# Earlier start of the seven-product scheme, part-way through the second block of rows: operand slots, weight-sum order, conversion schedules and the hand-over on the tensor engine

A Trainium2 kernel in raw Bass, reviewed for correctness before it was run.

## The reference

~~~python
import numpy as np
import jax
import jax.numpy as jnp
def _softmax(x, axis=-1):
    return jax.nn.softmax(x, axis=axis)
def _gelu(x):
    return jax.nn.gelu(x, approximate=True)
def _silu(x):
    return jax.nn.silu(x)
def _sigmoid(x):
    return jax.nn.sigmoid(x)
def _layernorm(x, axis=-1, eps=1e-05):
    m = jnp.mean(x, axis=axis, keepdims=True)
    v = jnp.var(x, axis=axis, keepdims=True)
    return (x - m) / jnp.sqrt(v + eps)
def _scatter_add(tgt, idx, src, axis=0):
    return tgt.at[idx].add(src)
def _segment_sum(src, seg, n):
    return jax.ops.segment_sum(src, seg, n)
kernel_name = 'mk_cond_seq_d1_seqx_r2_8b4419'
def setup_inputs(seed: int=0):
    np.random.seed(seed)
    _w = jnp.asarray
    def _rec_inputs():
        import jax
        import jax.numpy as jnp
        _rk = jax.random.key(seed)
        x = -0.0003929 + 0.9999 * jax.random.normal(jax.random.fold_in(_rk, 1), (4, 1024, 512), jnp.float32)
        _lenS = 1024 - jax.random.randint(jax.random.fold_in(_rk, 7), (4,), 0, max(1, 1024 // 4) + 1, jnp.int32)
        _lenS2 = 1024 - jax.random.randint(jax.random.fold_in(_rk, 8), (4,), 0, max(1, 1024 // 4) + 1, jnp.int32)
        cond_256 = -0.0209273 + 1.04763 * jax.random.normal(jax.random.fold_in(_rk, 11), (4, 128), jnp.float32)
        return (x, cond_256)
    x, cond_256 = _rec_inputs()
    def _L0_cond_setup():
        import jax, jax.numpy as jnp
        import numpy as np
        EPS = 1e-06
        def act_quant(x):
            scale = 127.0 / jnp.clip(jnp.max(jnp.abs(x), axis=-1, keepdims=True), 1e-05, None)
            return jnp.clip(jnp.round(x * scale), -128.0, 127.0) / scale
        def weight_quant(w):
            scale = 1.0 / jnp.clip(jnp.mean(jnp.abs(w)), 1e-05, None)
            return jnp.clip(jnp.round(w * scale), -1.0, 1.0) / scale
        key = jax.random.key(seed)
        k0, k1, k2, k3, k4 = jax.random.split(key, 5)
        B, S, D, FF, C = (4, 2048, 512, 2048, 128)
        return {'x': jax.random.normal(k0, (B, S, D), jnp.float32), 'cond': jax.random.normal(k1, (B, C), jnp.float32), 'norm_w': jax.random.normal(k2, (D, C), jnp.float32) * 0.02, 'up_w': jax.random.normal(k3, (2 * FF, D), jnp.float32) * 0.02, 'down_w': jax.random.normal(k4, (D, FF), jnp.float32) * 0.02}
    _L0_cond_all = _L0_cond_setup()
    _L0_cond_in = {k: v for k, v in _L0_cond_all.items() if k in ('norm_w', 'up_w', 'down_w')}
    del _L0_cond_all
    return {'x': x, 'cond_256': cond_256, 'L0_cond_norm_w': _L0_cond_in['norm_w'], 'L0_cond_up_w': _L0_cond_in['up_w'], 'L0_cond_down_w': _L0_cond_in['down_w']}
def reference(x, cond_256, L0_cond_norm_w, L0_cond_up_w, L0_cond_down_w):
    import jax
    import jax.numpy as jnp
    def _L0_cond_ref(x, cond, norm_w, up_w, down_w):
        import jax, jax.numpy as jnp
        import numpy as np
        EPS = 1e-06
        def act_quant(x):
            scale = 127.0 / jnp.clip(jnp.max(jnp.abs(x), axis=-1, keepdims=True), 1e-05, None)
            return jnp.clip(jnp.round(x * scale), -128.0, 127.0) / scale
        def weight_quant(w):
            scale = 1.0 / jnp.clip(jnp.mean(jnp.abs(w)), 1e-05, None)
            return jnp.clip(jnp.round(w * scale), -1.0, 1.0) / scale
        scale = cond @ norm_w.T + 1.0
        ms = jnp.mean(x * x, axis=-1, keepdims=True)
        h = x * (scale[:, None, :] * jax.lax.rsqrt(ms + EPS))
        u = h @ up_w.T
        val, gate = jnp.split(u, 2, axis=-1)
        h = val * jax.nn.gelu(gate, approximate=False)
        hq = h + jax.lax.stop_gradient(act_quant(h) - h)
        wq = down_w + jax.lax.stop_gradient(weight_quant(down_w) - down_w)
        y = hq @ wq.T
        return y + x
    x = _L0_cond_ref(x, cond_256, L0_cond_norm_w, L0_cond_up_w, L0_cond_down_w)
    return x
_drawn_inputs = setup_inputs
def setup_inputs(seed=0):
    import zlib
    import numpy as np
    out = dict(_drawn_inputs(seed))
    spreads = {}
    factors = {}
    for name, (base, spread) in spreads.items():
        noise = np.random.default_rng([zlib.crc32(name.encode()), seed]).standard_normal(out[name].shape)
        drawn = base * np.exp(spread * noise) if base else spread * noise
        out[name] = jnp.asarray(drawn.astype(out[name].dtype))
    for name, factor in factors.items():
        out[name] = (out[name] * factor).astype(out[name].dtype)
    return out
~~~

## The kernel before

This version passed the check below.

Parts that the change does not touch are left out, as marked.

~~~python
import math
from contextlib import ExitStack
import concourse.bass as bass
from concourse import mybir
P = 128
Q = 32
ALU = mybir.AluOpType
ACT = mybir.ActivationFunctionType
F32 = mybir.dt.float32
I32 = mybir.dt.int32
FP16 = mybir.dt.float16
BF16 = mybir.dt.bfloat16
FP8 = mybir.dt.float8e4
AX = mybir.AxisListType
ROUND = 1.5 * 2.0 ** 23
EXPONENT = 0x7F800000
RSQRT_SEED = 0x5F3759DF
W_TOP = 2.0 ** 14
X_TOP = 2.0 ** 8
EPS = 1e-6
QMAX = 127.0
STEP16 = 2.0 ** -24
CLIP = 1e-5
# ... lines 24 to 26 left out
NOP = 7
# ... lines 28 to 36 left out
):
    T, D = x_rows.shape
    NB, _, cols = x_cols.shape
    C, B = cond_t.shape
    J = up_t.shape[0]
    KT = D // P
    TB = T // NB
    HB = TB // 2
    TT = TB // P
    WJ = 2 * KT * P
    WO = NOP * 2 * P
    WA = 4 * 2 * P
    WS = 4 * 2 * P
    WL = WA + WS
    PAD = 2 * P
    XO = NOP * 2 * HB
    PER_B = NB // B
    DC = WJ // D
    ND = J // DC
    NJ = NB * J
    LS = 4
    RS = 4
    NV = 3
    NG = 2
    assert C == P and TB == 512 and D == 512 and cols == KT * TB and J == 16 and WJ == DC * D and NB == 8
    x_rows = x_rows.rearrange("(b p i) d -> b p (i d)", p=P, i=TT)
    out = out.rearrange("(b p i) d -> b p (i d)", p=P, i=TT)
    SUM_AT = (20, 21, 22, 23, 24, 25, 26, 27, 28, 30, 31, 32, 33, 36, 37, 38)
    SUM_PLACE = (2, 3, 0, 1) * 4
    SUM_AHEAD = (2, 2, 1) + (2,) * 10 + (4, 4, 4)
    def sum_user(k):
        return max((i for i in range(k) if SUM_PLACE[i] == SUM_PLACE[k]), default=None)
    def in_seven(n):
        return n >= 2 * J
    def sevens(n):
        return n - 2 * J
    def made(c):
        if c < 2:
            return (XB11, XB12, XB21, XB22)
        return (XB11, XT1, XT2, XT3, XB21, XB22, XN4)
    def made_before(c):
        return sum(len(made(k)) for k in range(c))
    def made_at(c, k):
        return made_before(c) + made(c).index(k) + 1
    Q_ORDER = [*range(2, J), 0, 1]
    Q_AT = {j: k for k, j in enumerate(Q_ORDER)}
    Q_FIRST = 3
    Q_COUNT = (2,) * 8
    D_AT = 10
    LOAD_DOWN_AT = (10, 10, 11, 11, 11, 12, 12, 14, 15, 16, 17, 17, 18, 18, 18, 19)
    LOW_DOWN_AT = (12, 13, 14, 15, 15, 16, 16, 16, 17, 17, 18, 18, 18, 19, 19, 20)
    NR = 7
    RS_DRAM = 4
    V_FIRST = 2
    NORM_AT = (3, 4, 6, 7)
    T_AT = {XT1: 5, XT2: 8, XT3: 11, XN4: 11}
    HIGH_AT = {XB11: 5, XT1: 6, XT2: 9, XT3: 12, XB21: 12, XB22: 12, XN4: 12}
    LOW_AT = {XB11: 9, XT1: 10, XT2: 12, XT3: 13, XB21: 15, XB22: 15, XN4: 15}
    HIGH_EARLY = {XB11: 2, XT1: 2, XT2: 2, XT3: 2, XB21: 3, XB22: 3, XN4: 3}
    def h_home(b, j):
        return J + j if j < 2 and b % 2 == 1 else j
    D_SEVEN = range(2, NB - 1)
    D_START = 11
    HD = D // 2
    NK = J // 2
    K_ORDER = [*range(1, NK), 0]
    PAIR = ((0, 2), (1, 3))
    def d_index(b):
# ... lines 105 to 114 left out
    with ExitStack() as ctx:
        def sb(name, shape, dt):
            return ctx.enter_context(nc.sbuf_tensor(name, shape, dt))
        def sem(name):
            return ctx.enter_context(nc.semaphore(name))
        rs_dram = nc.dram_tensor("rs_dram", [NB, P * TT], F32, kind="Internal").ap()
        lo_dram = nc.dram_tensor("w_lo_dram", [J, P, WL], FP16, kind="Internal").ap()
# ... lines 122 to 188 left out
        ps_v = ctx.enter_context(nc.psum_tensor("ps_v", [P, NV, TB], F32))
        ps_g = ctx.enter_context(nc.psum_tensor("ps_g", [P, NG, TB], F32))
        ps_y = ctx.enter_context(nc.psum_tensor("ps_y", [P, 2, TB], F32))
        ps_m = ctx.enter_context(nc.psum_tensor("ps_m", [P, TB], F32))
# ... lines 193 to 274 left out
        RS_STEPS = 11
        PEAK_STEPS = 11
# ... lines 277 to 294 left out
        def operand(k):
            return {
                XB11: xt[:, 0:2, 0:HB],
                XB12: xt[:, 0:2, HB:TB],
                XT1: ta[:],
                XT2: tb[:],
                XT3: xt[:, 0:2, HB:TB],
                XB21: xt[:, 2:4, 0:HB],
                XB22: xt[:, 2:4, HB:TB],
                XN4: ta[:],
            }[k]
        def x_part(parts, c, k):
            if c < 2:
                at = (c % 2) * XO + (0 if k in (XB11, XB12) else 2) * TB
                half = 0 if k in (XB11, XB21) else HB
                return parts[:, at:at + 2 * TB].rearrange("p (a n) -> p a n", a=2)[:, :, half:half + HB]
            at = ((c % 2) * NOP + k) * 2 * HB
            return parts[:, at:at + 2 * HB].rearrange("p (a n) -> p a n", a=2)
        def wb(j):
            return PAD + j * WO
        def sum_raw(k):
            place = SUM_PLACE[k]
            if place < 2:
                return sums[:, place * WS:(place + 1) * WS].rearrange("p (a n) -> p a n", a=2)
            half = dw_room[:, J * D // 2:].bitcast(F32)
            return half[:, (place - 2) * WS:(place - 1) * WS].rearrange("p (a n) -> p a n", a=2)
        def sum_loads(k):
            return sum(1 for i in range(k + 1) if SUM_PLACE[i] == SUM_PLACE[k])
        def sum_tile(k):
            return xs[:, k % 2, :].bitcast(FP16)
        def sum_store(k):
            return sum_stored[k % 2], 16 * (k // 2 + 1)
        block = ctx.enter_context(nc.Block())
        @block.sync
        def _(sp):
            def load_up(j):
                if j >= RS:
                    sp.wait_ge(w_ready, j - RS + 1)
                sp.dma_start(raw[j % RS], up_t[j]).then_inc(up_loaded[j % RS], 16)
            def store_lo(j):
                sp.wait_ge(w_ready, j + 1)
                sp.dma_start(lo_dram[j][:, 0:WA], w_lo[:, (j % LS) * WL:(j % LS) * WL + WA]).then_inc(lo_stored[j % LS], 16)
            def load_sum(k):
                user = sum_user(k)
                if user is not None:
                    sp.wait_ge(ws_ready, user + 1)
                elif SUM_PLACE[k] < 2:
                    sp.wait_ge(dw_ready, J)
                else:
                    sp.wait_ge(d_summed, ND)
                sp.dma_start(sum_raw(k), up_t[k].rearrange("p (a n) -> p a n", a=2)).then_inc(sum_loaded[SUM_PLACE[k]], 16)
            def store_sum(k):
                stored, _ = sum_store(k)
                sp.wait_ge(ws_ready, k + 1)
                sp.dma_start(lo_dram[k][:, WA:WL], sum_tile(k)).then_inc(stored, 16)
            def load_lo(n):
                j = n % J
                sp.wait_ge(val_ready, n - LS + 1)
                at = (n % LS) * WL
                if n < 3 * J:
                    sp.wait_ge(lo_stored[j % LS], 16 * (j // LS + 1))
                if in_seven(n):
                    if n < 3 * J:
                        stored, count = sum_store(j)
                        sp.wait_ge(stored, count)
                    sp.dma_start(w_lo[:, at + PAD:at + WL], lo_dram[j][:, PAD:WL]).then_inc(lo_loaded[n % LS], 16)
                else:
                    sp.dma_start(w_lo[:, at:at + WA], lo_dram[j][:, 0:WA]).then_inc(lo_loaded[n % LS], 16)
            def load_xt(c):
                if c >= 1:
                    sp.wait_ge(x_lo_ready, made_before(c) - (1 if c >= 3 else 0))
                sp.dma_start(xt[:].rearrange("p k n -> p (k n)"), x_cols[c]).then_inc(xt_loaded, 16)
            def load_xs(c, i):
                t = xs_tile(c, i)
                if t >= 2:
                    sp.wait_ge(sumsq_ready, TT + t + 1)
                if c > RS_DRAM and i < 2:
                    sp.wait_ge(xn_ready, c * KT)
                if c == 4 and i < 2:
                    stored, count = sum_store(J - 2 + t % 2)
                    sp.wait_ge(stored, count)
                sp.dma_start(xs[:, t % 2, :], x_rows[c][:, i * D:(i + 1) * D]).then_inc(xs_loaded[t % 2], 16)
            def store_rs(c):
# ... lines 378 to 419 left out
            for half in range(2):
                sp.dma_start(xs_first[:, half * 2 * D:(half + 1) * 2 * D],
                             x_rows[0][:, half * 2 * D:(half + 1) * 2 * D]).then_inc(xs_first_loaded[half], 16)
            load_up(0)
            load_xt(0)
# ... lines 425 to 428 left out
            for n in range(NJ):
# ... lines 430 to 482 left out
                if b == NB - 1 and j in (4, 5, 6):
                    if j == 4:
                        sp.wait_ge(x_lo_ready, made_before(NB))
                        sp.wait_ge(scale_rows, NB - 1)
                    load_late(2 * (j - 4))
# ... lines 488 to 492 left out
            for half in range(2):
                sp.wait_ge(y_done, NB * TT + half)
                sp.dma_start(out[NB - 1][:, (TT - 1) * D + half * D // 2:(TT - 1) * D + (half + 1) * D // 2],
                             res_late[5][:, half * D // 2:(half + 1) * D // 2]).then_inc(late_stored, 16)
            for k in range(2):
                sp.wait_ge(y_stored[k], (NB * TT - 6) // 2 * 16)
            sp.wait_ge(late_stored, 7 * 16)
        @block.tensor
        def _(pe):
            met = set()
            def product(n, op, xop, bank, half, start=False):
                b, j = divmod(n, J)
                if (b, xop) not in met:
                    met.add((b, xop))
                    pe.wait_ge(x_hi_ready, made_at(b, xop))
                    pe.wait_ge(x_lo_ready, made_at(b, xop))
                to = bank[:, half * HB:(half + 1) * HB]
                for kt in range(2):
# ... lines 511 to 517 left out
            def plain(n, op, xops, bank, start=False):
                b, j = divmod(n, J)
                for xop in xops:
                    if (b, xop) not in met:
                        met.add((b, xop))
                        pe.wait_ge(x_hi_ready, made_at(b, xop))
                        pe.wait_ge(x_lo_ready, made_at(b, xop))
                for kt in range(2):
                    wh = wb(j) + (op * 2 + kt) * P
# ... lines 527 to 533 left out
            def direct_first(n):
# ... lines 535 to 547 left out
                else:
# ... lines 549 to 552 left out
                    product(n, OA11, XB12, ps_g[:, n % NG, :], 1)
            def direct_second(n):
                if n >= 1:
                    plain(n, OA12, (XB21, XB22), ps_g[:, n % NG, :]).then_inc(gate_ready, 1)
                    plain(n, OA22, (XB21, XB22), ps_v[:, n % NV, :]).then_inc(val_ready, 1)
                else:
                    product(n, OA12, XB21, ps_g[:, n % NG, :], 0)
                    product(n, OA22, XB21, ps_v[:, n % NV, :], 0)
                    product(n, OA12, XB22, ps_g[:, n % NG, :], 1).then_inc(gate_ready, 1)
                    product(n, OA22, XB22, ps_v[:, n % NV, :], 1).then_inc(val_ready, 1)
            def first_pair(n):
                pe.wait_ge(lo_loaded[n % LS], 16 * ((n - J) // LS + 1))
                if n < 3 * J:
                    pe.wait_ge(ws_ready, n % J + 1)
                if n >= NV:
                    pe.wait_ge(h_ready, n - NV + 1)
                bank = ps_v[:, n % NV, :]
                product(n, OA11, XB11, bank, 0, start=True)
                product(n, OS1, XT1, bank, 1).then_inc(pair_ready, 1)
            def second(n):
                pe.wait_ge(pair_copied, 2 * (sevens(n) + 1))
                product(n, OS2, XT2, ps_v[:, n % NV, :], 0).then_inc(u2_ready, 1)
            def third(n):
                pe.wait_ge(g_seeded, sevens(n) + 1)
                product(n, OS3, XT3, ps_v[:, n % NV, :], 0).then_inc(u3_ready, 1)
            def gates(n):
                bank = ps_g[:, n % NG, :]
                product(n, OA12, XB21, bank, 0)
                product(n, OS4, XB22, bank, 1).then_inc(gate_ready, 1)
            def fourth(n):
                pe.wait_ge(v2_ready, sevens(n) + 1)
                product(n, OA22, XN4, ps_v[:, n % NV, :], 0).then_inc(val_ready, 1)
            def turn(k, column):
                return pe.transpose(ps_y[:, 1, k * P:(k + 1) * P], column.to_broadcast([P, P]), ident[:])
            def turn_peak(j):
# ... lines 588 to 590 left out
                pe.matmul(ps_y[:, 1, (j % 2) * P:(j % 2 + 1) * P], peak_top[:, j % 2:j % 2 + 1].to_broadcast([P, P]),
                          ident_top, start=True, stop=True).then_inc(w_rows, 1)
            def keep_busy(count):
                for _ in range(count):
                    pe.matmul(ps_v[:, 2, 0:P], ident_top, ident_top, start=True, stop=True)
# ... lines 596 to 604 left out
            def turn_max(b):
                pe.wait_ge(h_max_ready, (b + 1) * J)
                pe.wait_ge(xn_ready, min(b + 3, RS_DRAM) * KT)
                pe.wait_ge(q_ready, b * J)
                for i in range(TT):
                    last = pe.transpose(ps_m[:, i * P:(i + 1) * P], h_max[:, i * P:(i + 1) * P], ident[:])
                last.then_inc(max_rows, 1)
            def spread_scale(b):
# ... lines 613 to 615 left out
                last.then_inc(scale_rows, 1)
            def down(b, i, part=range(J)):
                r = y_row(b, i)
                if i == 0:
# ... lines 620 to 629 left out
            def d_product(to, left, right, start=False):
# ... lines 631 to 633 left out
                return last
            def d_low(half):
                return ps_y[:, 0, half * HD:(half + 1) * HD]
            def d_high(half):
                return ps_y[:, 1, half * HD:(half + 1) * HD]
            def d_pair(b, p):
# ... lines 640 to 682 left out
            for n in range(NJ + 1):
                b, j = divmod(n, J)
                seven, seven_before = n < NJ and in_seven(n), n >= 1 and in_seven(n - 1)
                if seven:
                    first_pair(n)
                elif n < NJ:
                    direct_first(n)
                if seven_before:
                    third(n - 1)
                    gates(n - 1)
                if n == 2 * J:
                    down(b - 2, 0)
                for c, p in d_chunk(n, 1):
                    d_second(c, p)
                for c, p in d_chunk(n, 2):
                    d_third(c, p)
                for c, p in d_chunk(n, 3):
                    d_fourth(c, p)
                if seven:
                    second(n)
                if seven_before:
                    fourth(n - 1)
                if n < NJ and not seven:
                    direct_second(n)
                if b == 0 and j + 2 < J:
                    turn_peak(j + 2)
                if n == NJ:
                    break
                if n == D_AT:
                    pe.wait_ge(d_sum_ready, 1)
                    pe.transpose(ps_y[:, 0, 0:P], d_sum[:].to_broadcast([P, P]), ident[:]).then_inc(d_rows, 1)
                for c in range(1, RS_DRAM):
                    if n == spread_rs_at(c):
                        spread_rs(c)
                for c, p in d_chunk(n, 0):
                    d_pair(c, p)
                for c, p in d_chunk(n, 2):
                    d_gates(c, p)
                if b >= 2 and b - 2 not in D_SEVEN and j < 3:
                    down(b - 2, j + 1)
                if 1 <= b and j == 2 and not by_vector(b - 1):
                    spread_scale(b - 1)
                if b >= 1 and b - 1 not in D_SEVEN and j == J - 1 and n + 1 != 2 * J:
                    down(b - 1, 0)
                if 1 <= b and j == 1 and not by_vector(b - 1):
                    turn_max(b - 1)
            down(NB - 2, 2)
            turn_max(NB - 1)
            down(NB - 2, 3, range(NK))
            spread_scale(NB - 1)
            down(NB - 2, 3, range(NK, J))
            banks = [ps_v[:, 0, :], ps_v[:, 1, :], ps_v[:, 2, :], ps_g[:, 0, 0:D // 2], ps_g[:, 1, 0:D // 2]]
            def last_down(j, i):
# ... lines 736 to 750 left out
        def _(act):
            def copies(n):
                act.wait_ge(pair_ready, sevens(n) + 1)
                act.wait_ge(g_ready, n - NG + 1)
                act.copy(ps_g[:, n % NG, 0:HB], ps_v[:, n % NV, 0:HB]).then_inc(pair_copied, 1)
                if sevens(n) >= 2:
                    act.wait_ge(v2_ready, sevens(n) - 1)
                act.copy(p5[:, sevens(n) % 2, :], ps_v[:, n % NV, HB:TB]).then_inc(pair_copied, 1)
            def d_copies(b, p):
                act.wait_ge(dp_ready, 2 * d_index(b) + p + 1)
                act.copy(ps_y[:, 1, 0:HD], ps_y[:, 0, 0:HD]).then_inc(dp_copied, 1)
                act.copy(d_copy[p], ps_y[:, 0, HD:D]).then_inc(dp_copied, 1)
            def gelu(n):
# ... lines 764 to 768 left out
                act.activation(g[:, n % 3, :], ps_g[:, n % NG, :], ACT.Gelu,
                               scale=w_unscale[:, n % J:n % J + 1]).then_inc(g_ready, 1)
            def absolute(n):
                b, j = divmod(n, J)
                at = h_home(b, j) * TB
                act.wait_ge(h_ready, n + 1)
                act.activation(g[:, n % 3, :], h[:, at:at + TB], ACT.Abs).then_inc(h_abs_ready, 1)
            def square(c, i):
                if i == 0 and c >= 1:
# ... lines 778 to 794 left out
                act.wait_ge(rs_loaded, 16 * (c - RS_DRAM + 1))
                act.copy(xs[:, 1, :].rearrange("p (i q) -> p i q", i=TT),
                         xs[:, 0, :].rearrange("p (q i) -> p i q", i=TT)).then_inc(rs_rows, 1)
            def high(c, k):
                if k in (XB11, XB12):
                    act.wait_ge(xn_ready, c * KT + 2)
                elif k in (XB21, XB22):
                    act.wait_ge(xn_ready, c * KT + 4)
                else:
                    act.wait_ge(t_ready, (c - 2) * 4 + {XT1: 1, XT2: 2, XT3: 3, XN4: 4}[k])
                if c >= 2:
                    act.wait_ge(val_ready, (c - 1) * J)
                act.copy(x_part(x_hi, c, k), operand(k)).then_inc(x_hi_ready, 1)
            def weight_bound(j):
                act.wait_ge(up_loaded[j % RS], (j // RS + 1) * 16)
                if j >= 2:
                    act.wait_ge(w_clamped, j - 1)
                act.activation(w_hi[:, wb(j) - PAD:wb(j) - PAD + WA].bitcast(BF16), raw[j % RS], ACT.Abs,
                               accum_out=peak[:, j % 2:j % 2 + 1]).then_inc(w_peak, 1)
            def weight_high(j):
                act.wait_ge(w_scaled, j + 1)
                act.activation(w_hi[:, wb(j) - PAD:wb(j) - PAD + WA], raw[j % RS], ACT.Copy,
                               scale=w_scale[:, j:j + 1]).then_inc(w_hi_ready, 1)
            def sum_high(k):
                act.wait_ge(s_step, 4 * (k + 1))
                act.wait_ge(val_ready, J + min(k + 2, J))
                act.activation(w_hi[:, wb(k) + WA - PAD:wb(k) + WO].rearrange("p (a n) -> p a n", a=2), sum_raw(k), ACT.Copy,
                               scale=w_scale[:, k:k + 1]).then_inc(ws_hi_ready, 1)
            def sum_down(k):
                act.wait_ge(down_sum_loaded[k % 4], (k // 4 + 1) * 16)
                if k >= 2:
                    act.wait_ge(d_summed, k - 1)
                act.activation(res[:, k % 2, :].bitcast(BF16), down_sum_raw[k % 4], ACT.Abs,
                               accum_out=d_sums[:, k:k + 1]).then_inc(d_summed, 1)
            def low_down(k):
                act.wait_ge(d_pass, 2 * k + 2)
                act.activation(dw[:, k * D:(k + 1) * D], down_raw[k % NR], ACT.Copy, bias=-ROUND,
                               saturate=False).then_inc(dw_ready, 1)
            square(0, 0)
# ... lines 834 to 842 left out
            for n in range(NJ + 2):
# ... lines 844 to 851 left out
                    if j + 2 < J:
                        weight_bound(j + 2)
                    if n >= 1:
                        gelu(n - 1)
                if n >= 2:
                    absolute(n - 2)
                if 1 <= n < NJ + 1 and b >= 1:
                    gelu(n - 1)
                if b == 0:
                    if j == 9:
                        high(1, XB11)
                        high(1, XB12)
                    if j == 10:
                        high(1, XB21)
                        high(1, XB22)
                for k in range(J):
                    if n == SUM_AT[k]:
                        sum_high(k)
                if 1 <= b < NB - 1:
                    for k in made(b + 1):
                        if j == (HIGH_EARLY if b < 3 else HIGH_AT)[k]:
                            high(b + 1, k)
                for c in range(1, NB):
                    for i in range(TT):
# ... lines 876 to 886 left out
        def _(pool):
# ... lines 888 to 893 left out
            def sum_weights(k):
                a21, a22, a11, a12 = [sum_raw(k)[:, i // 2, (i % 2) * 2 * P:(i % 2 + 1) * 2 * P] for i in range(4)]
                pool.wait_ge(sum_loaded[SUM_PLACE[k]], sum_loads(k) * 16)
                pool.tensor_tensor(a22, a21, a22, ALU.add).then_inc(s_step, 1)
                pool.wait_ge(s_step, 4 * k + 1)
# ... lines 899 to 903 left out
            def weight_clamp(j):
# ... lines 905 to 907 left out
                pool.tensor_scalar(peak_top[:, j % 2:j % 2 + 1], peak[:, j % 2:j % 2 + 1], 2.0 ** -100, 2.0 ** 110,
                                   ALU.max, ALU.min).then_inc(w_clamped, 1)
            def weight_unscale(j):
                pool.wait_ge(w_scaled, j + 1)
# ... lines 912 to 917 left out
            def quantize_down(k):
# ... lines 919 to 921 left out
                pool.wait_ge(d_pass, 2 * k + 1)
                pool.tensor_scalar(part, part, ROUND + 1.0, ROUND - 1.0, ALU.min, ALU.max).then_inc(d_pass, 1)
            def low_first(k):
                pool.wait_ge(x_hi_ready, made_at(0, k))
                pool.wait_ge(x_lo_ready, made_at(0, k) - 1)
                pool.tensor_tensor(x_part(x_lo, 0, k), operand(k), x_part(x_hi, 0, k),
                                   ALU.subtract).then_inc(x_lo_ready, 1)
            weight_clamp(0)
            weight_unscale(0)
# ... lines 931 to 946 left out
            def down_terms():
                pool.wait_ge(ws_ready, J)
                for k in range(NK):
                    part = slice(k, k + 1)
# ... lines 951 to 984 left out
        def _(dve):
            def power_of_two(slot, step, count, top, scale):
                a, p = peak_all[:, slot:slot + 1], p2[:, slot:slot + 1]
                dve.wait_ge(step, count)
                dve.tensor_scalar(p.bitcast(I32), a.bitcast(I32), EXPONENT, None, ALU.bitwise_and).then_inc(step, 1)
                dve.wait_ge(step, count + 1)
                return dve.tensor_scalar(scale.bitcast(I32), p.bitcast(I32), -1.0,
                                         float((254 << 23) + int(math.log2(top)) * (1 << 23)), ALU.mult, ALU.add)
            def weight_scale(j):
# ... lines 994 to 997 left out
                if j >= 2:
                    dve.wait_ge(w_unscaled, 2 * (j - 1))
                power_of_two(slot, w_step, 2 * j + 1, W_TOP, w_scale[:, j:j + 1]).then_inc(w_scaled, 1)
            def weight_low(j):
                dve.wait_ge(w_scaled, j + 1)
                dve.wait_ge(w_hi_ready, j + 1)
                if j >= LS:
                    dve.wait_ge(val_ready, j - LS + 1)
                    dve.wait_ge(lo_stored[j % LS], 16 * (j // LS))
                dve.scalar_tensor_tensor(out=w_lo[:, (j % LS) * WL:(j % LS) * WL + WA], in0=raw[j % RS],
                                         scalar=w_scale[:, j:j + 1], in1=w_hi[:, wb(j) - PAD:wb(j) - PAD + WA],
                                         op0=ALU.mult, op1=ALU.subtract).then_inc(w_ready, 1)
            def sum_low(k):
                dve.wait_ge(ws_hi_ready, k + 1)
                dve.wait_ge(sumsq_ready, 3 * TT)
                if k >= 2:
                    stored, count = sum_store(k - 2)
                    dve.wait_ge(stored, count)
                dve.scalar_tensor_tensor(out=sum_tile(k).rearrange("p (a n) -> p a n", a=2), in0=sum_raw(k),
                                         scalar=w_scale[:, k:k + 1],
                                         in1=w_hi[:, wb(k) + WA - PAD:wb(k) + WO].rearrange("p (a n) -> p a n", a=2),
                                         op0=ALU.mult, op1=ALU.subtract).then_inc(ws_ready, 1)
            def rsqrt(c):
                base = c * RS_STEPS
                if c == 0:
                    dve.wait_ge(sumsq_first, TT)
                else:
                    dve.wait_ge(sumsq_ready, c * TT)
                if c >= 1:
                    dve.wait_ge(rs_rows, c)
# ... lines 1028 to 1047 left out
                        last.then_inc(rs_ready, 1)
            def norm(c, kt):
                dve.wait_ge(rs_rows, c + 1)
                dve.wait_ge(xt_loaded, (c + 1) * 16)
                at = kt * B + c // PER_B
                rows = ps_m[:] if c < RS_DRAM else xs[:, 1, :]
                dve.scalar_tensor_tensor(out=xt[:, kt, :], in0=xt[:, kt, :], scalar=cs[:, at:at + 1], in1=rows,
                                         op0=ALU.mult, op1=ALU.mult).then_inc(xn_ready, 1)
            def difference(c, k):
                before = (c - 2) * 4
                if k == XT1:
                    dve.wait_ge(xn_ready, c * KT + 2)
                    if by_vector(c - 2):
                        dve.wait_ge(peak_step, (c - 2 - V_FIRST) * PEAK_STEPS + 1)
                    dve.tensor_tensor(ta[:], xt[:, 0:2, HB:TB], xt[:, 0:2, 0:HB], ALU.subtract).then_inc(t_ready, 1)
                elif k == XT2:
                    dve.wait_ge(xn_ready, c * KT + 4)
                    dve.wait_ge(t_ready, before + 1)
                    if by_vector(c - 2):
                        dve.wait_ge(scale_rows, c - 1)
                    dve.tensor_tensor(tb[:], xt[:, 2:4, HB:TB], ta[:], ALU.subtract).then_inc(t_ready, 1)
                elif k == XT3:
                    dve.wait_ge(t_ready, before + 1)
                    dve.tensor_tensor(xt[:, 0:2, HB:TB], xt[:, 2:4, HB:TB], xt[:, 0:2, HB:TB],
                                      ALU.subtract).then_inc(t_ready, 1)
                else:
                    dve.wait_ge(t_ready, before + 2)
                    dve.wait_ge(x_lo_ready, made_at(c, XT1))
                    dve.tensor_tensor(ta[:], xt[:, 2:4, 0:HB], tb[:], ALU.subtract).then_inc(t_ready, 1)
            def low(c, k):
                dve.wait_ge(x_hi_ready, made_at(c, k))
                if (c, k) == (0, XB21):
                    dve.wait_ge(x_lo_ready, made_at(0, XB12))
                dve.tensor_tensor(x_part(x_lo, c, k), operand(k), x_part(x_hi, c, k),
                                  ALU.subtract).then_inc(x_lo_ready, 1)
            def seed_gate(n):
                dve.wait_ge(u2_ready, sevens(n) + 1)
# ... lines 1085 to 1090 left out
            def hidden(n):
                b, j = divmod(n, J)
                at = h_home(b, j) * TB
                dve.wait_ge(val_ready, n + 1)
                dve.wait_ge(g_ready, n + 1)
                if b >= 1 and j >= 2:
# ... lines 1097 to 1112 left out
            def turn_peaks(b):
                dve.wait_ge(h_max_ready, (b + 1) * J)
                dve.wait_ge(x_hi_ready, made_before(b + 1))
                dve.wait_ge(x_lo_ready, made_before(b + 1))
                dve.transpose(turned, h_max[:]).then_inc(max_rows, 1)
                dve.wait_ge(max_rows, b + 1)
# ... lines 1119 to 1167 left out
            def quantized(b, j, to):
                at = h_home(b, j) * TB
                dve.wait_ge(scale_rows, b + 1)
                if 1 <= b < NB - 1:
                    dve.wait_ge(y_ready, b * TT)
                dve.tensor_tensor(to[:, j * TB:(j + 1) * TB], h[:, at:at + TB], ps_m[:], ALU.mult).then_inc(q_ready, 1)
            def residual(b, i, bank):
                u = y_tile(b, i)
# ... lines 1176 to 1200 left out
            dve.tensor_scalar(peak_all[:, 2:3], peak_all[:, 2:3], 2.0 ** -100, 2.0 ** 110, ALU.max,
                              ALU.min).then_inc(cs_step, 1)
            power_of_two(2, cs_step, 3, X_TOP, cs_scale[:]).then_inc(cs_scaled, 1)
            dve.tensor_scalar(cs_unscale[:], p2[:, 2:3], 1.0 / (W_TOP * X_TOP), None, ALU.mult).then_inc(cs_step, 1)
# ... lines 1205 to 1222 left out
            for n in range(NJ + 2):
# ... lines 1224 to 1230 left out
                if b == 0:
                    if j + 1 < J:
                        weight_low(j + 1)
                    if n == D_AT:
                        dve.wait_ge(d_summed, ND)
                        dve.tensor_reduce(d_sum[:], d_sums[:], AX.X, ALU.add).then_inc(d_sum_ready, 1)
                    if j == 7:
                        norm(1, 0)
                        norm(1, 1)
                    if j == 8:
                        norm(1, 2)
                        norm(1, 3)
                    if j == 10:
                        low(1, XB11)
                        low(1, XB12)
                    if j == 12:
                        low(1, XB21)
                        low(1, XB22)
                if 1 <= n < NJ + 1 and in_seven(n - 1):
                    second_val(n - 1)
                k = j - Q_FIRST
                tiles = []
                if 1 <= b < NB and 0 <= k < len(Q_COUNT):
                    tiles = Q_ORDER[sum(Q_COUNT[:k]):sum(Q_COUNT[:k + 1])]
                for t in tiles:
                    quantized(b - 1, t, q)
                if n >= 2:
                    peak_of(n - 2)
                if b >= 2 and b - 2 not in D_SEVEN and j < 4 and n < NJ:
                    residual(b - 2, j, ps_y[:, j % 2, :])
                for c, p in d_chunk(n, 3):
                    residual(c, 2 * p, ps_y[:, 1, :])
                if n < NJ and in_seven(n):
                    seed_gate(n)
                for c, p in d_chunk(n, 1):
# ... lines 1266 to 1293 left out
                    for kt in range(KT):
                        norm(b + 1, kt)
                for k in range(J):
                    if n == SUM_AT[k]:
                        sum_low(k)
                if 1 <= b < NB and j == 1 and by_vector(b - 1):
                    turn_peaks(b - 1)
                if 1 <= b < NB and j == 1 and by_vector(b - 1):
                    gather_peaks(b - 1)
                if 1 <= b < 3:
                    if j == 2:
                        difference(b + 1, XT1)
                        difference(b + 1, XT2)
                        low(b + 1, XB11)
                        difference(b + 1, XT3)
                        low(b + 1, XT1)
                        difference(b + 1, XN4)
                    if j == 15:
                        for k in (XT2, XT3, XB21, XB22, XN4):
                            low(b + 1, k)
                if 3 <= b < NB - 1:
                    for k in (XT1, XT2, XT3, XN4):
                        if j == T_AT[k]:
                            difference(b + 1, k)
                    for k in made(b + 1):
                        if j == LOW_AT[k]:
                            low(b + 1, k)
                for c in range(1, NB):
                    if n == rsqrt_at(c):
                        rsqrt(c)
            row_scales(NB - 1)
            row_dequant(NB - 1)
            for j in range(J):
                quantized(NB - 1, j, q_last)
            residual(NB - 2, 2, ps_y[:, 0, :])
# ... lines 1329 to 1332 left out
            for half in range(2):
                cols = slice(half * D // 2, (half + 1) * D // 2)
                dve.wait_ge(y_ready, NB * TT + half)
                dve.scalar_tensor_tensor(out=res_late[5][:, cols], in0=ps_g[:, half, 0:D // 2],
                                         scalar=dequant[:, (NB - 1) % 2, TT - 1:TT], in1=res_late[5][:, cols],
                                         op0=ALU.mult, op1=ALU.add).then_inc(y_done, 1)
def kernel(x, cond_256, L0_cond_norm_w, L0_cond_up_w, L0_cond_down_w):
# ... lines 1340 to 1346 left out
    FF = down.shape[1]
    TB, KT, J = 512, D // 128, FF // 128
# ... lines 1349 to 1359 left out
    for name, a in laid.items():
        a = _np.ascontiguousarray(a)
        arrays[f"in_{name}_dram"] = a
        args.append(nc.dram_tensor(f"in_{name}_dram", a.shape, _mybir.dt.from_np(a.dtype), kind="ExternalInput").ap())
    args.append(nc.dram_tensor("out_0_dram", rows.shape, _mybir.dt.float32, kind="ExternalOutput").ap())
# ... lines 1365 to 1368 left out
~~~

## The change

The up projection multiplies 2x2 sub-blocks with eight products at first and with a seven-product Winograd scheme later. The change moves the switch from the start of block 2 (n = 32) to tile 9 of block 1 (n = 25), so seven more tiles use the cheaper form. Block 1 therefore makes eight operands, the weight sums are formed in the order in which the tiles now need them, and XN4 gets a place that the neighbouring block does not occupy. The last direct tile's second half fills the wait behind the first seven-product pair, and the vector and scalar work of the early blocks is spread over more steps.

~~~diff
--- before.py
+++ after.py
@@ -60,20 +60,26 @@
     NG = 2
     assert C == P and TB == 512 and D == 512 and cols == KT * TB and J == 16 and WJ == DC * D and NB == 8
     x_rows = x_rows.rearrange("(b p i) d -> b p (i d)", p=P, i=TT)
     out = out.rearrange("(b p i) d -> b p (i d)", p=P, i=TT)
-    SUM_AT = (20, 21, 22, 23, 24, 25, 26, 27, 28, 30, 31, 32, 33, 36, 37, 38)
+    FIRST = 9
+    N7 = J + FIRST
+    SUM_TILE = [*range(FIRST, J), *range(FIRST)]
+    SUM_POS = {j: k for k, j in enumerate(SUM_TILE)}
+    SUM_AT = range(20, 36)
     SUM_PLACE = (2, 3, 0, 1) * 4
-    SUM_AHEAD = (2, 2, 1) + (2,) * 10 + (4, 4, 4)
+    SUM_AHEAD = (2, 2, 1) + (2,) * 13
     def sum_user(k):
         return max((i for i in range(k) if SUM_PLACE[i] == SUM_PLACE[k]), default=None)
     def in_seven(n):
-        return n >= 2 * J
+        return n >= N7
     def sevens(n):
-        return n - 2 * J
+        return n - N7
     def made(c):
-        if c < 2:
+        if c == 0:
             return (XB11, XB12, XB21, XB22)
+        if c == 1:
+            return (XB11, XB12, XB21, XB22, XT1, XT2, XT3, XN4)
         return (XB11, XT1, XT2, XT3, XB21, XB22, XN4)
     def made_before(c):
         return sum(len(made(k)) for k in range(c))
     def made_at(c, k):
@@ -81,8 +87,9 @@
     Q_ORDER = [*range(2, J), 0, 1]
     Q_AT = {j: k for k, j in enumerate(Q_ORDER)}
     Q_FIRST = 3
     Q_COUNT = (2,) * 8
+    Q_COUNT_FIRST = (3, 3, 2, 2, 2, 2, 1, 1)
     D_AT = 10
     LOAD_DOWN_AT = (10, 10, 11, 11, 11, 12, 12, 14, 15, 16, 17, 17, 18, 18, 18, 19)
     LOW_DOWN_AT = (12, 13, 14, 15, 15, 16, 16, 16, 17, 17, 18, 18, 18, 19, 19, 20)
     NR = 7
@@ -91,9 +98,14 @@
     NORM_AT = (3, 4, 6, 7)
     T_AT = {XT1: 5, XT2: 8, XT3: 11, XN4: 11}
     HIGH_AT = {XB11: 5, XT1: 6, XT2: 9, XT3: 12, XB21: 12, XB22: 12, XN4: 12}
     LOW_AT = {XB11: 9, XT1: 10, XT2: 12, XT3: 13, XB21: 15, XB22: 15, XN4: 15}
-    HIGH_EARLY = {XB11: 2, XT1: 2, XT2: 2, XT3: 2, XB21: 3, XB22: 3, XN4: 3}
+    T_EARLY = {XT1: 3, XT2: 5, XT3: 8, XN4: 11}
+    HIGH_EARLY = {XB11: 3, XT1: 4, XT2: 6, XT3: 9, XB21: 9, XB22: 10, XN4: 12}
+    LOW_EARLY = {XB11: 4, XT1: 8, XT2: 12, XT3: 13, XB21: 14, XB22: 15, XN4: 15}
+    T_FIRST = {XT1: 10, XT2: 10, XT3: 11, XN4: 13}
+    HIGH_FIRST = {XB11: 8, XB12: 8, XB21: 9, XB22: 9, XT1: 11, XT2: 11, XT3: 12, XN4: 14}
+    LOW_FIRST = {XB11: 9, XB12: 9, XB21: 11, XB22: 12, XT1: 12, XT2: 13, XT3: 13, XN4: 15}
     def h_home(b, j):
         return J + j if j < 2 and b % 2 == 1 else j
     D_SEVEN = range(2, NB - 1)
     D_START = 11
@@ -303,14 +315,23 @@
                 XB22: xt[:, 2:4, HB:TB],
                 XN4: ta[:],
             }[k]
         def x_part(parts, c, k):
-            if c < 2:
-                at = (c % 2) * XO + (0 if k in (XB11, XB12) else 2) * TB
-                half = 0 if k in (XB11, XB21) else HB
-                return parts[:, at:at + 2 * TB].rearrange("p (a n) -> p a n", a=2)[:, :, half:half + HB]
-            at = ((c % 2) * NOP + k) * 2 * HB
-            return parts[:, at:at + 2 * HB].rearrange("p (a n) -> p a n", a=2)
+            def halves(at):
+                return parts[:, at:at + 2 * TB].rearrange("p (a n) -> p a n", a=2)
+            def slot(half, place):
+                at = (half * NOP + place) * 2 * HB
+                return parts[:, at:at + 2 * HB].rearrange("p (a n) -> p a n", a=2)
+            if k == XN4:
+                return slot(0, 6) if c % 2 == 1 else halves(XO)[:, :, HB:TB]
+            if c < 2 and k in (XB11, XB12, XB21, XB22):
+                first = 0 if k in (XB11, XB21) else HB
+                return halves(c * XO + (0 if k in (XB11, XB12) else 2 * TB))[:, :, first:first + HB]
+            if c % 2 == 0:
+                return slot(0, k)
+            if k == XB11:
+                return halves(XO)[:, :, 0:HB]
+            return slot(1, {XB21: 2, XB22: 3, XT1: 4, XT2: 5, XT3: 6}[k])
         def wb(j):
             return PAD + j * WO
         def sum_raw(k):
             place = SUM_PLACE[k]
@@ -341,29 +362,29 @@
                 elif SUM_PLACE[k] < 2:
                     sp.wait_ge(dw_ready, J)
                 else:
                     sp.wait_ge(d_summed, ND)
-                sp.dma_start(sum_raw(k), up_t[k].rearrange("p (a n) -> p a n", a=2)).then_inc(sum_loaded[SUM_PLACE[k]], 16)
+                sp.dma_start(sum_raw(k), up_t[SUM_TILE[k]].rearrange("p (a n) -> p a n", a=2)).then_inc(sum_loaded[SUM_PLACE[k]], 16)
             def store_sum(k):
                 stored, _ = sum_store(k)
                 sp.wait_ge(ws_ready, k + 1)
-                sp.dma_start(lo_dram[k][:, WA:WL], sum_tile(k)).then_inc(stored, 16)
+                sp.dma_start(lo_dram[SUM_TILE[k]][:, WA:WL], sum_tile(k)).then_inc(stored, 16)
             def load_lo(n):
                 j = n % J
                 sp.wait_ge(val_ready, n - LS + 1)
                 at = (n % LS) * WL
                 if n < 3 * J:
                     sp.wait_ge(lo_stored[j % LS], 16 * (j // LS + 1))
                 if in_seven(n):
                     if n < 3 * J:
-                        stored, count = sum_store(j)
+                        stored, count = sum_store(SUM_POS[j])
                         sp.wait_ge(stored, count)
                     sp.dma_start(w_lo[:, at + PAD:at + WL], lo_dram[j][:, PAD:WL]).then_inc(lo_loaded[n % LS], 16)
                 else:
                     sp.dma_start(w_lo[:, at:at + WA], lo_dram[j][:, 0:WA]).then_inc(lo_loaded[n % LS], 16)
             def load_xt(c):
                 if c >= 1:
-                    sp.wait_ge(x_lo_ready, made_before(c) - (1 if c >= 3 else 0))
+                    sp.wait_ge(x_lo_ready, made_before(c) - (1 if c >= 2 else 0))
                 sp.dma_start(xt[:].rearrange("p k n -> p (k n)"), x_cols[c]).then_inc(xt_loaded, 16)
             def load_xs(c, i):
                 t = xs_tile(c, i)
                 if t >= 2:
@@ -562,9 +583,9 @@
                     product(n, OA22, XB22, ps_v[:, n % NV, :], 1).then_inc(val_ready, 1)
             def first_pair(n):
                 pe.wait_ge(lo_loaded[n % LS], 16 * ((n - J) // LS + 1))
                 if n < 3 * J:
-                    pe.wait_ge(ws_ready, n % J + 1)
+                    pe.wait_ge(ws_ready, SUM_POS[n % J] + 1)
                 if n >= NV:
                     pe.wait_ge(h_ready, n - NV + 1)
                 bank = ps_v[:, n % NV, :]
                 product(n, OA11, XB11, bank, 0, start=True)
@@ -689,10 +710,10 @@
                     direct_first(n)
                 if seven_before:
                     third(n - 1)
                     gates(n - 1)
-                if n == 2 * J:
-                    down(b - 2, 0)
+                if n == N7:
+                    direct_second(n - 1)
                 for c, p in d_chunk(n, 1):
                     d_second(c, p)
                 for c, p in d_chunk(n, 2):
                     d_third(c, p)
@@ -701,9 +722,9 @@
                 if seven:
                     second(n)
                 if seven_before:
                     fourth(n - 1)
-                if n < NJ and not seven:
+                if n + 1 < N7:
                     direct_second(n)
                 if b == 0 and j + 2 < J:
                     turn_peak(j + 2)
                 if n == NJ:
@@ -721,9 +742,9 @@
                 if b >= 2 and b - 2 not in D_SEVEN and j < 3:
                     down(b - 2, j + 1)
                 if 1 <= b and j == 2 and not by_vector(b - 1):
                     spread_scale(b - 1)
-                if b >= 1 and b - 1 not in D_SEVEN and j == J - 1 and n + 1 != 2 * J:
+                if b >= 1 and b - 1 not in D_SEVEN and j == J - 1:
                     down(b - 1, 0)
                 if 1 <= b and j == 1 and not by_vector(b - 1):
                     turn_max(b - 1)
             down(NB - 2, 2)
@@ -800,11 +821,11 @@
                     act.wait_ge(xn_ready, c * KT + 2)
                 elif k in (XB21, XB22):
                     act.wait_ge(xn_ready, c * KT + 4)
                 else:
-                    act.wait_ge(t_ready, (c - 2) * 4 + {XT1: 1, XT2: 2, XT3: 3, XN4: 4}[k])
+                    act.wait_ge(t_ready, (c - 1) * 4 + {XT1: 1, XT2: 2, XT3: 3, XN4: 4}[k])
                 if c >= 2:
-                    act.wait_ge(val_ready, (c - 1) * J)
+                    act.wait_ge(val_ready, N7 if (c, k) == (2, XN4) else (c - 1) * J)
                 act.copy(x_part(x_hi, c, k), operand(k)).then_inc(x_hi_ready, 1)
             def weight_bound(j):
                 act.wait_ge(up_loaded[j % RS], (j // RS + 1) * 16)
                 if j >= 2:
@@ -815,12 +836,13 @@
                 act.wait_ge(w_scaled, j + 1)
                 act.activation(w_hi[:, wb(j) - PAD:wb(j) - PAD + WA], raw[j % RS], ACT.Copy,
                                scale=w_scale[:, j:j + 1]).then_inc(w_hi_ready, 1)
             def sum_high(k):
+                j = SUM_TILE[k]
                 act.wait_ge(s_step, 4 * (k + 1))
-                act.wait_ge(val_ready, J + min(k + 2, J))
-                act.activation(w_hi[:, wb(k) + WA - PAD:wb(k) + WO].rearrange("p (a n) -> p a n", a=2), sum_raw(k), ACT.Copy,
-                               scale=w_scale[:, k:k + 1]).then_inc(ws_hi_ready, 1)
+                act.wait_ge(val_ready, (J if j + 1 < FIRST else 0) + min(j + 2, J))
+                act.activation(w_hi[:, wb(j) + WA - PAD:wb(j) + WO].rearrange("p (a n) -> p a n", a=2), sum_raw(k), ACT.Copy,
+                               scale=w_scale[:, j:j + 1]).then_inc(ws_hi_ready, 1)
             def sum_down(k):
                 act.wait_ge(down_sum_loaded[k % 4], (k // 4 + 1) * 16)
                 if k >= 2:
                     act.wait_ge(d_summed, k - 1)
@@ -857,14 +879,11 @@
                     absolute(n - 2)
                 if 1 <= n < NJ + 1 and b >= 1:
                     gelu(n - 1)
                 if b == 0:
-                    if j == 9:
-                        high(1, XB11)
-                        high(1, XB12)
-                    if j == 10:
-                        high(1, XB21)
-                        high(1, XB22)
+                    for k in made(1):
+                        if j == HIGH_FIRST[k]:
+                            high(1, k)
                 for k in range(J):
                     if n == SUM_AT[k]:
                         sum_high(k)
                 if 1 <= b < NB - 1:
@@ -1007,16 +1026,17 @@
                 dve.scalar_tensor_tensor(out=w_lo[:, (j % LS) * WL:(j % LS) * WL + WA], in0=raw[j % RS],
                                          scalar=w_scale[:, j:j + 1], in1=w_hi[:, wb(j) - PAD:wb(j) - PAD + WA],
                                          op0=ALU.mult, op1=ALU.subtract).then_inc(w_ready, 1)
             def sum_low(k):
+                j = SUM_TILE[k]
                 dve.wait_ge(ws_hi_ready, k + 1)
                 dve.wait_ge(sumsq_ready, 3 * TT)
                 if k >= 2:
                     stored, count = sum_store(k - 2)
                     dve.wait_ge(stored, count)
                 dve.scalar_tensor_tensor(out=sum_tile(k).rearrange("p (a n) -> p a n", a=2), in0=sum_raw(k),
-                                         scalar=w_scale[:, k:k + 1],
-                                         in1=w_hi[:, wb(k) + WA - PAD:wb(k) + WO].rearrange("p (a n) -> p a n", a=2),
+                                         scalar=w_scale[:, j:j + 1],
+                                         in1=w_hi[:, wb(j) + WA - PAD:wb(j) + WO].rearrange("p (a n) -> p a n", a=2),
                                          op0=ALU.mult, op1=ALU.subtract).then_inc(ws_ready, 1)
             def rsqrt(c):
                 base = c * RS_STEPS
                 if c == 0:
@@ -1053,9 +1073,9 @@
                 rows = ps_m[:] if c < RS_DRAM else xs[:, 1, :]
                 dve.scalar_tensor_tensor(out=xt[:, kt, :], in0=xt[:, kt, :], scalar=cs[:, at:at + 1], in1=rows,
                                          op0=ALU.mult, op1=ALU.mult).then_inc(xn_ready, 1)
             def difference(c, k):
-                before = (c - 2) * 4
+                before = (c - 1) * 4
                 if k == XT1:
                     dve.wait_ge(xn_ready, c * KT + 2)
                     if by_vector(c - 2):
                         dve.wait_ge(peak_step, (c - 2 - V_FIRST) * PEAK_STEPS + 1)
@@ -1239,20 +1259,18 @@
                         norm(1, 1)
                     if j == 8:
                         norm(1, 2)
                         norm(1, 3)
-                    if j == 10:
-                        low(1, XB11)
-                        low(1, XB12)
-                    if j == 12:
-                        low(1, XB21)
-                        low(1, XB22)
+                    for k in (XT1, XT2, XT3, XN4):
+                        if j == T_FIRST[k]:
+                            difference(1, k)
                 if 1 <= n < NJ + 1 and in_seven(n - 1):
                     second_val(n - 1)
                 k = j - Q_FIRST
                 tiles = []
-                if 1 <= b < NB and 0 <= k < len(Q_COUNT):
-                    tiles = Q_ORDER[sum(Q_COUNT[:k]):sum(Q_COUNT[:k + 1])]
+                count = Q_COUNT if b > 1 else Q_COUNT_FIRST
+                if 1 <= b < NB and 0 <= k < len(count):
+                    tiles = Q_ORDER[sum(count[:k]):sum(count[:k + 1])]
                 for t in tiles:
                     quantized(b - 1, t, q)
                 if n >= 2:
                     peak_of(n - 2)
@@ -1299,25 +1317,17 @@
                 if 1 <= b < NB and j == 1 and by_vector(b - 1):
                     turn_peaks(b - 1)
                 if 1 <= b < NB and j == 1 and by_vector(b - 1):
                     gather_peaks(b - 1)
-                if 1 <= b < 3:
-                    if j == 2:
-                        difference(b + 1, XT1)
-                        difference(b + 1, XT2)
-                        low(b + 1, XB11)
-                        difference(b + 1, XT3)
-                        low(b + 1, XT1)
-                        difference(b + 1, XN4)
-                    if j == 15:
-                        for k in (XT2, XT3, XB21, XB22, XN4):
-                            low(b + 1, k)
-                if 3 <= b < NB - 1:
+                for k in made(1):
+                    if n == LOW_FIRST[k]:
+                        low(1, k)
+                if 1 <= b < NB - 1:
                     for k in (XT1, XT2, XT3, XN4):
-                        if j == T_AT[k]:
+                        if j == (T_EARLY if b < 3 else T_AT)[k]:
                             difference(b + 1, k)
                     for k in made(b + 1):
-                        if j == LOW_AT[k]:
+                        if j == (LOW_EARLY if b < 3 else LOW_AT)[k]:
                             low(b + 1, k)
                 for c in range(1, NB):
                     if n == rsqrt_at(c):
                         rsqrt(c)
~~~

## The check

The check is the build for the chip, then a run in the instruction-level simulator with its race detector on. The run must end, and the outputs must be finite and agree with the reference within bounds. The ways it can end:

A. it passes
B. a data race: two accesses to the same memory (SBUF, PSUM or DRAM) that nothing orders, a PSUM bank conflict among them
C. a semaphore race: a wait that different increments can meet, or an increment or clear that is not ordered with a wait and can change what the wait sees
D. deadlock or hang: instructions wait on each other for ever, whether the build finds the cycle, the simulator stops, or the run times out
E. NaN or inf turns up in an output or on the way
F. wrong values: finite, but they differ from the reference by more than the check allows
G. a read of memory that was never written or still holds another tile's data, or an access out of bounds
H. the build refuses the kernel: no space, an operand or instruction that the hardware rules do not allow, or a check of the builder such as low-precision accumulation
I. the chip stops the program with an error

## The review, before the run

**Operand slots, highest risk.** With TB = 512, each half of `x_hi`/`x_lo` holds seven slots of 512 columns, numbered 0–13 here.
- Block 0 uses slots 0–3. Block 1 uses 7–10 for the direct operands, 11–13 for XT1–XT3 and slot 6 for XN4.
- Block 2 uses 0–5, plus the second halves inside 7 and 8, which were block 1's XB12. XB12 is last read by direct tile 24, and `N7 if (c, k) == (2, XN4)` waits for val_ready 25, which is exactly that tile.
- Block 2's other operands wait for 16, so block 0 is finished.
- Block 3 waits for 32 and takes the first halves of 7 and 8, 9–13 and slot 6. It misses block 2's XN4.
- Later blocks repeat this. It assumes XN4 is index 6, which fits the old addressing.

**xt, ta, tb in block 1.** XT3 overwrites XB12 in `xt`.
- `high(1, XB12)` runs at 8 and `low(1, XB12)` at 9. XT1 runs at 10, and XT3 at 11 waits for XT1 through t_ready, so both reads are over.
- XN4 overwrites `ta` at 13. It waits for x_lo_ready 9, which `low(1, XT1)` posts at 12.
- `load_xt(2)` waits for 12 − 1 = 11, the low part of XT3. That is issued after XN4's difference has read `xt`; only `ta` is still needed.
- `difference(2, XT1)` waits for xn_ready 10, posted after `low(1, XN4)` in DVE order.

**Counts.** `made(1)` has eight entries, so made_before(2) = 12 and made_before(3) = 19. HIGH_FIRST, LOW_FIRST, HIGH_EARLY and LOW_EARLY are all non-decreasing in the order of `made`, so each increment has the meaning its waiter expects. Both t_ready users moved to `(c - 1) * 4`.

**Weight sums.**
- Position k handles tile 9..15, then 0..8. Load, store, scale column, `w_hi` place, PE wait and `load_lo` all use SUM_TILE or SUM_POS.
- Each sum's last operand lands on A21 of tile j+1. For j+1 < 9 the wait is J + j + 2, the direct use in block 1. For the others it is min(j + 2, 16), the use in block 0. j = 8 needs tile 9 in block 0, hence 10, which is right.
- Sum k is made at n = 20 + k and consumed at 25 + k. The raw load at 18 + k waits for ws_ready k − 3, from step 16 + k.

**Hand-over on PE.**
- `first_pair(25)` takes ps_v bank 1 after h_ready 23. `direct_second(24)` then writes ps_v bank 0 and ps_g bank 0 while ACT copies into ps_g bank 1.
- `second(25)` waits for ACT's copies, which need pair_ready 1 and g_ready 24. There is no cycle with `gelu(24)`.
- gate_ready and val_ready still rise in tile order.
- The written bits of ps_g bank 1 are set over all 512 columns by direct tile 23, so `gates(25)` accumulates on the seeded data. The Trainium skill's PSUM page says engine writes do not change those bits.

**Smaller items.**
- Q_COUNT_FIRST sums to 16 and is never behind the old cumulative counts.
- `down(0, 0)` moves to n = 31. Its q tiles are complete at 26, and its reader comes at 32.
- `copies` first writes `p5` at 25, after ACT's last `low_down` at 20.
- Numerics match those already used in later blocks.

**Least trust.** Two things lie in omitted lines.
- The place of `store_sum(k)` against `load_lo(25 + k)` in the SP queue: a store queued behind its own load would hang. The five-step gap makes that unlikely.
- Possible early scratch sharing `ta`, `tb` or the spare x slots. The differences and conversions left these alone until block 2 was normalised and now write them from n = 10; such a share could be a race. No visible line shows one. `down_raw` in `ta` is unlikely, because the old difference at n = 18 would already have raced with any place still in use then.

Chances: A 66%, B 12%, C 2%, D 11%, E 1%, F 4%, G 2%, H 1%, I 1%.

Forecast: A

## The result

The version passed the check. It also gave the right result on a Trainium2 chip.

## An earlier try

An earlier version of this change failed with a data race:

~~~text
RaceCondition: Single-core race (core 0)
READ(xt) without proper synchronization with prior op WRITE(xt) that updates xt_loaded to 48, but this READ only waited on xt_loaded >= 32. The prior op is SDMA packets on HWDGE queue of SP (qSPDynamicHW) engines 0,1,2,3,4,5,6,7,8,9,10,11,12,13,14,15 (#58 on engine 0).
Prior Instruction I-149 :  SP DMACopy wait:S[x_lo_ready]>=11 out=[dt.float32@xt_set:[[2048, 128], [1, 2048]]] in=[dt.float32@in_x_cols_dram_set+524288:[[2048, 128], [1, 2048]]] queue=qSPDynamicHW mode=Copy oob_is_err=True cce_op=AluOpType.bypass single_packet=False ant_dge_precooked=True  update:S[xt_loaded]+=16
Current Instruction I-10048 : DVE TensorTensor wait:S[x_lo_ready]>=9 out=[dt.float32@ta_set:[[512, 128], [1, 512]]] in=[dt.float32@xt_set+1024:[[2048, 128], [512, 2], [1, 256]], dt.float32@tb_set:[[512, 128], [1, 512]]] op=AluOpType.subtract  update:S[t_ready]++1
~~~

From that version to this one:

~~~diff
--- before.py
+++ after.py
@@ -96,21 +96,21 @@
     RS_DRAM = 4
     V_FIRST = 2
     NORM_AT = (3, 4, 6, 7)
     T_AT = {XT1: 5, XT2: 8, XT3: 11, XN4: 11}
     HIGH_AT = {XB11: 5, XT1: 6, XT2: 9, XT3: 12, XB21: 12, XB22: 12, XN4: 12}
     LOW_AT = {XB11: 9, XT1: 10, XT2: 12, XT3: 13, XB21: 15, XB22: 15, XN4: 15}
     T_EARLY = {XT1: 3, XT2: 5, XT3: 8, XN4: 11}
     HIGH_EARLY = {XB11: 3, XT1: 4, XT2: 6, XT3: 9, XB21: 9, XB22: 10, XN4: 12}
     LOW_EARLY = {XB11: 4, XT1: 8, XT2: 12, XT3: 13, XB21: 14, XB22: 15, XN4: 15}
-    T_FIRST = {XT1: 10, XT2: 10, XT3: 11, XN4: 14}
-    HIGH_FIRST = {XB11: 8, XB12: 8, XB21: 9, XB22: 9, XT1: 11, XT2: 11, XT3: 12, XN4: 15}
-    LOW_FIRST = {XB11: 9, XB12: 9, XB21: 11, XB22: 12, XT1: 12, XT2: 13, XT3: 13, XN4: 17}
+    T_FIRST = {XT1: 10, XT2: 10, XT3: 11, XN4: 13}
+    HIGH_FIRST = {XB11: 8, XB12: 8, XB21: 9, XB22: 9, XT1: 11, XT2: 11, XT3: 12, XN4: 14}
+    LOW_FIRST = {XB11: 9, XB12: 9, XB21: 11, XB22: 12, XT1: 12, XT2: 13, XT3: 13, XN4: 15}
     def h_home(b, j):
         return J + j if j < 2 and b % 2 == 1 else j
     D_SEVEN = range(2, NB - 1)
     D_START = 11
     HD = D // 2
     NK = J // 2
     K_ORDER = [*range(1, NK), 0]
     PAIR = ((0, 2), (1, 3))
     def d_index(b):
~~~

## Which parts matter

Each of these was run through the same check:

- the change without its part at lines 358 to 694 (from `stored, count = sum_store(j)`) of the kernel before: deadlocked ("DeadlockException: Deadlock detected! / simulate(): machine quiescent with 19 timeline(s) still parked — deadlock: /   core 0 I-10209: parked on SemWait { wait: SyncWait { sync_type: semaphore, id: 144, ant_name: Some("sum_stored1"), wait_mode: sem_ge_imm, wait_value: Some(16), wait_reg: None }, receive_overhead_ns: 7 }")
- the change without its part at lines 705 to 806 (from `if n < NJ and not seven:`) of the kernel before: was refused by the build ("ValueError: I-7599: sem-ge-imm wait on semaphore #180 (t_ready) compares with -3, which the hardware reads as unsigned 4294967293. A wait value must be between 0 and 2147483647. /   line 1376, in kernel: r = _run(nc, [arrays], core_ids=[0])")

## Why

**Reload of `xt` after block 1.** This place broke the earlier try. `sp.wait_ge(x_lo_ready, made_before(c) - (1 if c >= 2 else 0))` gives 12 − 1 = 11 for `load_xt(2)`. In block 1 the eleventh increment comes from `low(1, XT3)`, since `made(1)` lists XT3 seventh, after block 0's four.

`difference(1, XN4)` still reads `xt[:, 2:4, 0:HB]` and waits only for counts posted earlier. It must therefore stand before `low(1, XT3)` in Vector order.

- In the earlier try it stood at step 14 and the low part at step 13. The load could start in between, and the detector reported the pair: the load at `x_lo_ready>=11` against the subtract at `x_lo_ready>=9`.
- Now both fall in step 13. In the body the `T_FIRST` loop stands above the `LOW_FIRST` loop, so the read is issued first.

The other readers of `xt` are closed by the same count. Each `low` waits for its own `high` through `made_at(c, k)`, and XN4's conversions read `ta`. Keeping `c >= 3` would make the load wait for 12, which is later and by the code covers this read too; it was run only inside the group that deadlocked. The relaxation makes the step of XN4 matter.

**Order of the weight sums.** `load_lo(25)` handles tile 9. `SUM_POS[9]` is 0, so it waits for the first store on `sum_stored[0]`, 16. With `sum_store(j)` it would wait for `sum_stored[1]` at 80, the fifth odd store, `store_sum(9)`.

That store needs `sum_low(9)`, which is at Vector step 29. Vector meets `seed_gate(25)` at step 25. It needs `second(25)`, which follows `first_pair(25)` on the tensor engine, and `first_pair(25)` needs the data of `load_lo(25)`. This is a cycle.

The run without lines 358 to 694 deadlocked. Its printed wait, `sum_stored1` at 16, fits `sum_low(3)` at Vector step 23, which waits for `store_sum(1)`. In the passing version `load_lo(26)` needs `store_sum(1)`, so that store stands ahead of it in SP order. If SP stopped at `load_lo(25)` with the store behind it, the printed wait follows; the message does not name the holder.

That group also returned `first_pair` to `n % J + 1` and `load_xt` to `c >= 3`, and put `down(b - 2, 0)` at `n == 2 * J` back in place of `direct_second(n - 1)`. By the code the old wait in `first_pair` or the missing `direct_second(24)` could hang too, but none of these was run alone.

**Base of `t_ready`.** Block 1 now makes differences, so the base is `(c - 1) * 4`. The run without lines 705 to 806 kept `(c - 2) * 4` in `high`. XT1 of block 1 then compares with −4 + 1 = −3, the value the build refused. The refusal came first, so it tests nothing else in that group: the guard `n + 1 < N7`, the removed exception for `down`, and the wait for N7 are not run alone.

**Operand slots.** Block 2's XN4 lies in the half that held block 1's XB12, last read by direct tile 24. `N7 if (c, k) == (2, XN4)` waits for 25 tiles. Block 1's XN4 lies in slot 6, which block 2 does not use as long as XN4 is index 6 (that line is left out). A wait of 16 there would state too little; whether other waits would cover it is not run.

**Hand-over.** At n = 25 the tensor engine issues `first_pair(25)`, then `direct_second(24)`, then `second(25)`. The banks differ: `ps_v` 1 against 0, `ps_g` 1 against 0. `second(25)` waits for copies whose own waits are `pair_ready` 1 and `g_ready` 24. If the scalar engine meets `gelu(24)` first, its tile is already ahead of that wait.

**Not settled.** Which single lines of the first left-out group are needed, which of the second besides the base of `t_ready`, and how much slack the new steps have.

## On a chip

The reload of `xt` rests on the Vector engine finishing XN4's read before `low(1, XT3)` posts; the simulator accepted that order, and the Trainium skill's page on VectorE says that the next instruction waits for the pipe to empty, but also that one which is not held starts earlier, so the page does not settle this pair. A simulator pass alone leaves such engine timing open. The one chip run shown gave the right result, and nothing shown tells how often it was repeated.

## The review in hindsight

The forecast A was right. The step that decided it was: "`load_xt(2)` waits for 12 − 1 = 11, the low part of XT3. That is issued after XN4's difference has read `xt`; only `ta` is still needed." The earlier try raced on exactly this pair.

The step is right but leaves its ground unsaid. It does not say that both instructions fall in step 13, so that only the order of the two loops inside the Vector body separates them. That order is printed, and quoting it would have shown how narrow the margin is, because one step later for XN4 is the race.

The check of SUM_POS at every user and of `(c - 1) * 4` was also sound; the two runs with a part left out failed in those groups. The doubt about `store_sum(k)` against `load_lo(25 + k)` concerned lines left out and was closed by the pass.

A small slip: "The raw load at 18 + k waits for ws_ready k − 3" holds from k = 4 on; the first four loads wait for `d_summed` or `dw_ready`, and SUM_AHEAD is 1 for k = 2. It did no harm.

## What to carry to other kernels

When a reload waits for one count less than all conversions of a buffer, list every reader of that buffer. Check that each reader on the poster's engine stands before the instruction that posts the awaited count, down to the order within one loop trip, and that the poster waits, directly or through another wait, for the readers on other engines. Moving a reader by a single step can open a race although every count stays right.

When work is reordered, carry the new position through every semaphore that counts it: a wait on the old index can ask for work that sits behind the waiter. When a series of counts starts one block earlier, move its base in every wait on it, those inside the posting function included.
